# Attention value path in layer 0: the probability-times-V product moved from split hi/lo fp32r operands to plain fp32 operands, with its buffers, semaphores and waits reworked

A Trainium2 kernel in raw Bass, reviewed for correctness before it was run.

## The reference

~~~python
import numpy as np
import jax
import jax.numpy as jnp
def _softmax(x, axis=-1):
    return jax.nn.softmax(x, axis=axis)
def _gelu(x):
    return jax.nn.gelu(x, approximate=True)
def _silu(x):
    return jax.nn.silu(x)
def _sigmoid(x):
    return jax.nn.sigmoid(x)
def _layernorm(x, axis=-1, eps=1e-05):
    m = jnp.mean(x, axis=axis, keepdims=True)
    v = jnp.var(x, axis=axis, keepdims=True)
    return (x - m) / jnp.sqrt(v + eps)
def _scatter_add(tgt, idx, src, axis=0):
    return tgt.at[idx].add(src)
def _segment_sum(src, seg, n):
    return jax.ops.segment_sum(src, seg, n)
kernel_name = 'mk_seq_preln_d2_jaxref_r8_ee6dfa'
def setup_inputs(seed: int=0):
    np.random.seed(seed)
    _w = jnp.asarray
    def _L0_attn_setup():
        import jax, jax.numpy as jnp
        import numpy as np
        EMB = 256
        HEADS = 16
        G = 2
        HEAD_DIM = EMB // HEADS
        KV = HEADS // G
        B = 2
        S = 256
        def compute_rope(x):
            D = x.shape[2]
            half = D // 2
            inv_freq = 1.0 / 10000.0 ** (jnp.arange(0, half, dtype=jnp.float32) * 2.0 / D)
            pos = jnp.arange(x.shape[1], dtype=jnp.float32)
            ang = pos[:, None] * inv_freq[None, :]
            cos = jnp.concatenate([jnp.cos(ang), jnp.cos(ang)], axis=-1)[None, :, :, None]
            sin = jnp.concatenate([jnp.sin(ang), jnp.sin(ang)], axis=-1)[None, :, :, None]
            x1, x2 = (x[:, :, :half], x[:, :, half:])
            rot = jnp.concatenate([-x2, x1], axis=2)
            return x * cos + rot * sin
        key = jax.random.key(seed)
        ks = jax.random.split(key, 5)
        sc = 0.02
        return {'x': jax.random.normal(ks[0], (B, S, EMB), dtype=jnp.float32), 'W_Q': jax.random.normal(ks[1], (EMB, EMB), dtype=jnp.float32) * sc, 'W_K': jax.random.normal(ks[2], (EMB // G, EMB), dtype=jnp.float32) * sc, 'W_V': jax.random.normal(ks[3], (EMB // G, EMB), dtype=jnp.float32) * sc, 'W_O': jax.random.normal(ks[4], (EMB, EMB), dtype=jnp.float32) * sc}
    _L0_attn_in = _L0_attn_setup()
    def _L0_ffn_setup():
        import jax, jax.numpy as jnp
        import numpy as np
        E = 8
        K = 2
        DIM = 256
        INTER = 176
        N_SHARED = 2
        STD = 0.02
        key = jax.random.key(seed)
        ks = jax.random.split(key, 9)
        B, S = (2, 256)
        return {'x': jax.random.normal(ks[0], (B, S, DIM), dtype=jnp.float32), 'gate_w': jax.random.normal(ks[1], (E, DIM), dtype=jnp.float32) * STD, 'router_bias': jnp.zeros((E,), dtype=jnp.float32), 'W1': jax.random.normal(ks[2], (E, DIM, INTER), dtype=jnp.float32) * STD, 'W3': jax.random.normal(ks[3], (E, DIM, INTER), dtype=jnp.float32) * STD, 'W2': jax.random.normal(ks[4], (E, INTER, DIM), dtype=jnp.float32) * STD, 'sw1': jax.random.normal(ks[5], (N_SHARED * INTER, DIM), dtype=jnp.float32) * STD, 'sw3': jax.random.normal(ks[6], (N_SHARED * INTER, DIM), dtype=jnp.float32) * STD, 'sw2': jax.random.normal(ks[7], (DIM, N_SHARED * INTER), dtype=jnp.float32) * STD}
    _L0_ffn_in = _L0_ffn_setup()
    def _L1_attn_setup():
        import jax, jax.numpy as jnp
        import numpy as np
        ROPE_THETA = 10000.0
        def rope(t, rot_dim):
            S = t.shape[-2]
            half = rot_dim // 2
            inv_freq = 1.0 / ROPE_THETA ** (jnp.arange(0, rot_dim, 2, dtype=jnp.float32) / rot_dim)
            freqs = jnp.arange(S, dtype=jnp.float32)[:, None] * inv_freq[None, :]
            freqs = jnp.repeat(freqs, 2, axis=-1)
            cos, sin = (jnp.cos(freqs), jnp.sin(freqs))
            t_rot, t_pass = (t[..., :rot_dim], t[..., rot_dim:])
            x = t_rot.reshape(*t_rot.shape[:-1], half, 2)
            rh = jnp.stack([-x[..., 1], x[..., 0]], axis=-1).reshape(t_rot.shape)
            t_rot = t_rot * cos + rh * sin
            return jnp.concatenate([t_rot, t_pass], axis=-1)
        def feature_map(x):
            norm = jnp.sqrt(jnp.sum(x * x, axis=-1, keepdims=True))
            return x / jnp.maximum(norm, 1e-12)
        key = jax.random.key(seed)
        kx, kwi, kwo = jax.random.split(key, 3)
        B, S, D = (8, 512, 256)
        scale = 0.02
        return {'X': jax.random.normal(kx, (B, S, D), dtype=jnp.float32), 'W_in': jax.random.normal(kwi, (3 * D, D), dtype=jnp.float32) * scale, 'b_in': jnp.zeros((3 * D,), dtype=jnp.float32), 'W_out': jax.random.normal(kwo, (D, D), dtype=jnp.float32) * scale, 'b_out': jnp.zeros((D,), dtype=jnp.float32)}
    _L1_attn_in = _L1_attn_setup()
    def _L1_ffn_setup():
        import jax, jax.numpy as jnp
        import numpy as np
        EPS = 1e-08
        def _quantize(w):
            gamma = jnp.mean(jnp.abs(w))
            return jnp.clip(jnp.round(w / (gamma + EPS)), -1.0, 1.0)
        def _bitlinear(x, w):
            return jnp.matmul(x, _quantize(w).T)
        key = jax.random.key(seed)
        k1, k2, k3, k4 = jax.random.split(key, 4)
        d, h = (256, 704)
        x = jax.random.normal(k1, (4, 256, d), dtype=jnp.float32)
        w1 = jax.random.normal(k2, (h, d), dtype=jnp.float32)
        w2 = jax.random.normal(k3, (h, d), dtype=jnp.float32)
        w3 = jax.random.normal(k4, (d, h), dtype=jnp.float32)
        return {'x': x, 'w1': w1, 'w2': w2, 'w3': w3}
    _L1_ffn_in = _L1_ffn_setup()
    _d = {'L0_attn_x': _L0_attn_in['x'], 'L0_attn_W_Q': _L0_attn_in['W_Q'], 'L0_attn_W_K': _L0_attn_in['W_K'], 'L0_attn_W_V': _L0_attn_in['W_V'], 'L0_attn_W_O': _L0_attn_in['W_O'], 'L0_ffn_gate_w': _L0_ffn_in['gate_w'], 'L0_ffn_router_bias': _L0_ffn_in['router_bias'], 'L0_ffn_W1': _L0_ffn_in['W1'], 'L0_ffn_W3': _L0_ffn_in['W3'], 'L0_ffn_W2': _L0_ffn_in['W2'], 'L0_ffn_sw1': _L0_ffn_in['sw1'], 'L0_ffn_sw3': _L0_ffn_in['sw3'], 'L0_ffn_sw2': _L0_ffn_in['sw2'], 'L1_attn_W_in': _L1_attn_in['W_in'], 'L1_attn_b_in': _L1_attn_in['b_in'], 'L1_attn_W_out': _L1_attn_in['W_out'], 'L1_attn_b_out': _L1_attn_in['b_out'], 'L1_ffn_w1': _L1_ffn_in['w1'], 'L1_ffn_w2': _L1_ffn_in['w2'], 'L1_ffn_w3': _L1_ffn_in['w3']}
    _x0 = _d['L0_attn_x']
    _d['L0_attn_x'] = jax.random.normal(jax.random.fold_in(jax.random.key(seed), 1), (8, 256, 256), dtype=_x0.dtype)
    del _x0
    return _d
def reference(L0_attn_x, L0_attn_W_Q, L0_attn_W_K, L0_attn_W_V, L0_attn_W_O, L0_ffn_gate_w, L0_ffn_router_bias, L0_ffn_W1, L0_ffn_W3, L0_ffn_W2, L0_ffn_sw1, L0_ffn_sw3, L0_ffn_sw2, L1_attn_W_in, L1_attn_b_in, L1_attn_W_out, L1_attn_b_out, L1_ffn_w1, L1_ffn_w2, L1_ffn_w3):
    def _L0_attn_ref(x, W_Q, W_K, W_V, W_O):
        import jax, jax.numpy as jnp
        import numpy as np
        EMB = 256
        HEADS = 16
        G = 2
        HEAD_DIM = EMB // HEADS
        KV = HEADS // G
        B = 2
        S = 256
        def compute_rope(x):
            D = x.shape[2]
            half = D // 2
            inv_freq = 1.0 / 10000.0 ** (jnp.arange(0, half, dtype=jnp.float32) * 2.0 / D)
            pos = jnp.arange(x.shape[1], dtype=jnp.float32)
            ang = pos[:, None] * inv_freq[None, :]
            cos = jnp.concatenate([jnp.cos(ang), jnp.cos(ang)], axis=-1)[None, :, :, None]
            sin = jnp.concatenate([jnp.sin(ang), jnp.sin(ang)], axis=-1)[None, :, :, None]
            x1, x2 = (x[:, :, :half], x[:, :, half:])
            rot = jnp.concatenate([-x2, x1], axis=2)
            return x * cos + rot * sin
        Bsz, Sl, E = x.shape
        q = (x @ W_Q.T).reshape(Bsz, Sl, HEAD_DIM, HEADS)
        k = (x @ W_K.T).reshape(Bsz, Sl, HEAD_DIM, KV)
        v = (x @ W_V.T).reshape(Bsz, Sl, HEAD_DIM, KV)
        q = compute_rope(q)
        k = compute_rope(k)
        q = q.reshape(Bsz, Sl, HEAD_DIM, KV, G)
        scores = jnp.einsum('bsdkg,btdk->bkgst', q, k) / jnp.sqrt(jnp.float32(E))
        w = jax.nn.softmax(scores, axis=-1)
        ctx = jnp.einsum('bkgst,btdk->bkgsd', w, v)
        ctx = ctx.reshape(Bsz, HEADS, Sl, HEAD_DIM).transpose(0, 2, 1, 3).reshape(Bsz, Sl, E)
        return ctx @ W_O.T
    def _L0_ffn_ref(x, gate_w, router_bias, W1, W3, W2, sw1, sw3, sw2):
        import jax, jax.numpy as jnp
        import numpy as np
        E = 8
        K = 2
        DIM = 256
        INTER = 176
        N_SHARED = 2
        STD = 0.02
        B, S, D = x.shape
        X = x.reshape(-1, D)
        T = X.shape[0]
        logits = jnp.einsum('td,ed->te', X, gate_w)
        scores = jax.nn.sigmoid(logits)
        sel = scores + router_bias[None, :]
        _, idx = jax.lax.top_k(sel, K)
        w = jnp.take_along_axis(scores, idx, axis=1)
        w = w / jnp.clip(jnp.sum(w, axis=-1, keepdims=True), 1e-12)
        gate_full = jnp.zeros((T, E), dtype=w.dtype).at[jnp.arange(T)[:, None], idx].set(w)
        h1 = jnp.einsum('td,edh->eth', X, W1)
        h3 = jnp.einsum('td,edh->eth', X, W3)
        y = jnp.einsum('eth,ehd->etd', jax.nn.silu(h1) * h3, W2)
        out = jnp.einsum('etd,te->td', y, gate_full)
        shared = jnp.einsum('th,dh->td', jax.nn.silu(jnp.einsum('td,hd->th', X, sw1)) * jnp.einsum('td,hd->th', X, sw3), sw2)
        out = out + shared
        return out.reshape(B, S, D)
    def _L1_attn_ref(X, W_in, b_in, W_out, b_out):
        import jax, jax.numpy as jnp
        import numpy as np
        ROPE_THETA = 10000.0
        def rope(t, rot_dim):
            S = t.shape[-2]
            half = rot_dim // 2
            inv_freq = 1.0 / ROPE_THETA ** (jnp.arange(0, rot_dim, 2, dtype=jnp.float32) / rot_dim)
            freqs = jnp.arange(S, dtype=jnp.float32)[:, None] * inv_freq[None, :]
            freqs = jnp.repeat(freqs, 2, axis=-1)
            cos, sin = (jnp.cos(freqs), jnp.sin(freqs))
            t_rot, t_pass = (t[..., :rot_dim], t[..., rot_dim:])
            x = t_rot.reshape(*t_rot.shape[:-1], half, 2)
            rh = jnp.stack([-x[..., 1], x[..., 0]], axis=-1).reshape(t_rot.shape)
            t_rot = t_rot * cos + rh * sin
            return jnp.concatenate([t_rot, t_pass], axis=-1)
        def feature_map(x):
            norm = jnp.sqrt(jnp.sum(x * x, axis=-1, keepdims=True))
            return x / jnp.maximum(norm, 1e-12)
        D = X.shape[-1]
        QKV = jnp.einsum('bsd,ed->bse', X, W_in) + b_in
        Q, K, V = jnp.split(QKV, 3, axis=-1)
        rot_dim = D // 2
        Q = rope(Q, rot_dim)
        K = rope(K, rot_dim)
        A = jnp.sum(feature_map(K) * V, axis=-2)
        Y = A[:, None, :] * Q
        Y = jnp.einsum('bsd,ed->bse', Y, W_out) + b_out
        return Y + X
    def _L1_ffn_ref(x, w1, w2, w3):
        import jax, jax.numpy as jnp
        import numpy as np
        EPS = 1e-08
        def _quantize(w):
            gamma = jnp.mean(jnp.abs(w))
            return jnp.clip(jnp.round(w / (gamma + EPS)), -1.0, 1.0)
        def _bitlinear(x, w):
            return jnp.matmul(x, _quantize(w).T)
        x1 = _bitlinear(x, w1)
        x2 = _bitlinear(x, w2)
        hidden = jax.nn.sigmoid(x1) * x2
        return _bitlinear(hidden, w3)
    x = L0_attn_x
    x = x + _L0_attn_ref(_layernorm(x, axis=-1), L0_attn_W_Q, L0_attn_W_K, L0_attn_W_V, L0_attn_W_O)
    x = x + _L0_ffn_ref(_layernorm(x, axis=-1), L0_ffn_gate_w, L0_ffn_router_bias, L0_ffn_W1, L0_ffn_W3, L0_ffn_W2, L0_ffn_sw1, L0_ffn_sw3, L0_ffn_sw2)
    x = x + _L1_attn_ref(_layernorm(x, axis=-1), L1_attn_W_in, L1_attn_b_in, L1_attn_W_out, L1_attn_b_out)
    x = x + _L1_ffn_ref(_layernorm(x, axis=-1), L1_ffn_w1, L1_ffn_w2, L1_ffn_w3)
    return x
_drawn_inputs = setup_inputs
def setup_inputs(seed=0):
    import zlib
    import numpy as np
    out = dict(_drawn_inputs(seed))
    spreads = {'L0_ffn_router_bias': (0.0, 0.585),
     'L1_attn_b_in': (0.0, 0.1),
     'L1_attn_b_out': (0.0, 0.1)}
    factors = {'L0_attn_W_Q': 8.0,
     'L0_attn_W_K': 8.0,
     'L0_attn_W_V': 5.375,
     'L0_attn_W_O': 5.39,
     'L0_ffn_gate_w': 4.187,
     'L0_ffn_W1': 3.399,
     'L0_ffn_W3': 3.362,
     'L0_ffn_W2': 3.356}
    for name, (base, spread) in spreads.items():
        noise = np.random.default_rng([zlib.crc32(name.encode()), seed]).standard_normal(out[name].shape)
        drawn = base * np.exp(spread * noise) if base else spread * noise
        out[name] = jnp.asarray(drawn.astype(out[name].dtype))
    for name, factor in factors.items():
        out[name] = (out[name] * factor).astype(out[name].dtype)
    return out
~~~

## The kernel before

This version passed the check below.

Parts that the change does not touch are left out, as marked.

~~~python
from contextlib import ExitStack
import numpy as np
import concourse.bass as bass
from concourse import mybir
F32 = mybir.dt.float32
F32R = mybir.dt.float32r
U32 = mybir.dt.uint32
ALU = mybir.AluOpType
ACT = mybir.ActivationFunctionType
AX = mybir.AxisListType
P = 128
D = 256
KD = D // P
BATCHES = 8
S = 256
NT = S // P
HEADS, KV, G, DH = 16, 8, 2, 16
EXPERTS, INTER, SHARED = 8, 176, 2
GROUPS = SHARED + EXPERTS
HID = GROUPS * INTER
CHUNKS = -(-HID // P)
FFN_HID = 704
FGROUPS = FFN_HID // INTER
FCHUNKS = -(-FFN_HID // P)
PAIR = 2 * INTER
W13 = GROUPS * PAIR + EXPERTS
LN_EPS = 1e-5
NORM_EPS2 = 1e-24
QUANT_EPS = 1e-8
O_QKV = 0
O_WO = O_QKV + KD * (D + 2 * P)
O_W13 = O_WO + KD * D
O_W2 = O_W13 + KD * W13
O_WIN = O_W2 + CHUNKS * D
O_WOUT = O_WIN + KD * 3 * D
WCOLS = O_WOUT + KD * D
PIECES = 8
PW = -(-(WCOLS - O_W13) // PIECES)
WCUTS = [0, O_W13] + [min(O_W13 + PW * (n + 1), WCOLS) for n in range(PIECES)]
TW = KD * FFN_HID
STAGE = max(PW, FCHUNKS * D, TW, O_W13)
SLOTS = 3
T_LAG, W_LAG = 1, 3
FT_LAG, FW_LAG = 0, 2
S_LAG, P_LAG = 2, 3
XCOPY_AT = 2
SCHED = "000001010110101101101101" + "111011111" + "11111111110"
ZSTEP = P
ZHALF = 3 * P + 2 * DH
ZCOLS = 2 * ZHALF + DH
# ... lines 51 to 57 left out
def build(nc, x, wpack, tern1, tern2, tern3, rbias, b_in, b_out, rope0, rope1, eye, out):
    ctx = ExitStack()
    with ctx:
        def sb(name, cols, dt=F32, where=ctx):
            return where.enter_context(nc.sbuf_tensor(name, [P, cols], dt))
        def sem(name):
            return ctx.enter_context(nc.semaphore(name))
# ... lines 65 to 83 left out
        nmax = [sb(f"nmax{i}", NT) for i in range(2)]
        rsum = sb("rsum", NT * HEADS)
        b_st = sb("b_st", NT * 6)
        b_mv = sb("b_mv", NT * 2)
# ... lines 88 to 94 left out
        r_idf = sb("r_idf", 8)
        r_m = sb("r_m", EXPERTS)
        r_sum = sb("r_sum", 4)
        gate = sb("gate", EXPERTS)
        ssq = sb("ssq", NT)
        ssm = sb("ssm", NT)
        krn = sb("krn", NT)
        asum = sb("asum", 3)
        thr = sb("thr", 3 * 2)
        xA = sb("xA", NT * D)
        qT = sb("qT", 8 * S, F32R)
        kT = sb("kT", 4 * S, F32R)
        z_hi = sb("z_hi", NT * ZCOLS, F32R)
        z_lo = sb("z_lo", NT * ZCOLS, F32R)
        with ExitStack() as early:
            ahT_hi = sb("ahT_hi", NT * D, F32R, early)
            ahT_lo = sb("ahT_lo", NT * D, F32R, early)
            hA = sb("hA", NT * D, F32, early)
            t1A = sb("t1A", 384, F32, early)
            t2A = sb("t2A", 384, F32, early)
            qs = sb("qs", 1024, F32R, early)
            ks = sb("ks", 512, F32R, early)
        cT_hi = sb("cT_hi", NT * D, F32R)
        cT_lo = sb("cT_lo", NT * D, F32R)
        pr = [sb(f"pr{i}", NT * S) for i in range(2)]
        pT_hi = [sb(f"pT_hi{i}", NT * S, F32R) for i in range(2)]
        pT_lo = [sb(f"pT_lo{i}", NT * S, F32R) for i in range(2)]
        with ExitStack() as prep:
            stage = [sb(f"stage{i}", STAGE, F32, prep) for i in range(SLOTS)]
        xB = sb("xB", NT * D)
        hB = sb("hB", NT * D)
        bhT_hi = sb("bhT_hi", NT * D, F32R)
        bhT_lo = sb("bhT_lo", NT * D, F32R)
        hid = sb("hid", HID)
        th = [sb(f"th{i}", INTER) for i in range(2)]
        up = [sb(f"up{i}", INTER) for i in range(2)]
        with ExitStack() as attn1:
            rt1, rt2, sq = (sb(n, 2 * P, F32, attn1) for n in ("rt1", "rt2", "sq"))
        hdT_hi = [sb(f"hdT_hi{i}", 512, F32R) for i in range(2)]
        hdT_lo = [sb(f"hdT_lo{i}", 512, F32R) for i in range(2)]
        bank = [ctx.enter_context(nc.psum_tensor(f"bank{i}", [P, 512], F32)) for i in range(8)]
        bS, bPT, bC = bank[0:2], bank[2], bank[3]
        bG, bTB, bY = bank[4:6], bank[6], bank[7]
        bHT = [bTB, bG[1]]
# ... lines 139 to 143 left out
        x_b = x.rearrange("b (t p) d -> b p t d", p=P)
        out_b = out.rearrange("b (t p) d -> b p t d", p=P)
        def W(part, at, k, width, a, b):
            return part[:, at + k * width + a:at + k * width + b]
        block = ctx.enter_context(nc.Block())
        stage_in = [sem(f"stage_in{i}") for i in range(SLOTS)]
        consts_in, x_in, xB_free = sem("consts_in"), sem("x_in"), sem("xB_free")
        setup_pool, zeros_ready = sem("setup_pool"), sem("zeros_ready")
        split_hi, split_lo = sem("split_hi"), sem("split_lo")
        abs_sum, abs_total, tern_done, quant_chain = sem("abs_sum"), sem("abs_total"), sem("tern_done"), sem("quant_chain")
        a_chain, a_mv_r, a_ve_r, a_rstd_r, a_h_r = (sem(f"a_{n}") for n in ("chain", "mv_r", "ve_r", "rstd_r", "h_r"))
        a_hps, a_hhi, a_hlo, a_pool = sem("a_hps"), sem("a_hhi"), sem("a_hlo"), sem("a_pool")
        a_qkv, a_raw, a_rope, a_zhi, a_zlo, a_sthi, a_stlo = (
            sem(f"a_{n}") for n in ("qkv", "raw", "rope", "zhi", "zlo", "sthi", "stlo"))
        a_stT, a_stev_act, a_stev_dve = sem("a_stT"), sem("a_stev_act"), sem("a_stev_dve")
        a_score, a_nmax, a_exp, a_rrec, a_rT, a_rcopy, a_ctx = (sem(f"a_{n}") for n in ("score", "nmax", "exp", "rrec", "rT", "rcopy", "ctx"))
        a_pps, a_phi, a_plo, a_pv = (sem(f"a_{n}") for n in ("pps", "phi", "plo", "pv"))
        a_chi, a_clo, a_wo, a_xmid = (sem(f"a_{n}") for n in ("chi", "clo", "wo", "xmid"))
        b_chain, b_xcopy, b_mv_r, b_ve_r, b_rstd_r, b_h_r = (sem(f"b_{n}") for n in ("chain", "xcopy", "mv_r", "ve_r", "rstd_r", "h_r"))
        b_hps, b_hhi, b_hlo = sem("b_hps"), sem("b_hhi"), sem("b_hlo")
        b_grp, b_route, b_gate, b_th, b_up, b_silu, b_hid = (sem(f"b_{n}") for n in ("grp", "route", "gate", "th", "up", "silu", "hid"))
        b_tps, b_thi, b_tlo, b_down, b_res1 = (sem(f"b_{n}") for n in ("tps", "thi", "tlo", "down", "res1"))
        b_qkv, b_qkvev, b_pool, b_rope, b_ssq, b_ssm, b_krn, b_kv, b_A, b_y = (
            sem(f"b_{n}") for n in ("qkv", "qkvev", "pool", "rope", "ssq", "ssm", "krn", "kv", "A", "y"))
        b_attn, b_hb, b_res, b_res2, b_fin = (sem(f"b_{n}") for n in ("attn", "hb", "res", "res2", "fin"))
        def at(b, per, k):
            return b * per + k
        NLN = 3
        NM, NF = NT * GROUPS, NT * FGROUPS
        NG = NM + NF
        TQ, FQ = -(-CHUNKS // 4), -(-FCHUNKS // 4)
        NQ = NT * (TQ + FQ)
# ... lines 176 to 182 left out
        MLP_SLOTS = NM + W_LAG + 1
        FFN_SLOTS = NF + FW_LAG + 1
        LN1_EARLY = GROUPS + W_LAG + 1
        NT_B = (NLN + 1) * NT
        A_SLOTS = 6 + HEADS + P_LAG + 5
        B_SLOTS = MLP_SLOTS + 9 + FFN_SLOTS
        PREP_SLOTS = PIECES + 4
        A_BEHIND = a_schedule(B_SLOTS, A_SLOTS)
        def together(first, second, n_first, n_second, behind):
            done = 0
            for i in range(n_first):
                next(first)
                for _ in range(behind[i]):
                    next(second)
                    done += 1
            assert done == n_second and not list(first) and not list(second), (len(list(first)), len(list(second)))
        def program(eng, prepare, stream_a, stream_b):
            together(stream_a(0), prepare(), A_SLOTS, PREP_SLOTS, [1 if i < PREP_SLOTS else 0 for i in range(A_SLOTS)])
# ... lines 201 to 204 left out
        def hT_bank(k):
            return bG[k] if k < NT else bHT[k % NT]
        def vview(ps, u):
            a = D + P + u * 4 * DH
            return ps[:, a:a + 4 * DH].rearrange("p (v d) -> p v d", d=DH)
        def zview(z, t, u):
            first, step = 1 + u * (ZHALF // DH), ZSTEP // DH
            return z[:, t * ZCOLS:(t + 1) * ZCOLS].rearrange("p (c d) -> p c d", d=DH)[:, first:first + 3 * step + 1:step, :]
        def stack_dst(j, t):
            dst = qT if j < 2 else kT
            a = 4 * j if j < 2 else 0
            return dst[:, :].rearrange("p (k n) -> p k n", n=S)[:, a:a + 4, t * P:(t + 1) * P]
        q4 = qs[:, :].rearrange("p (h s d) -> p h s d", s=4, d=DH)
        k4 = ks[:, :].rearrange("p (h s d) -> p h s d", s=4, d=DH)
        q1 = t1A[:, 0:D].rearrange("p (h o d) -> p h o d", o=1, d=DH).broadcast_to([P, HEADS, 2, DH])
        k1 = t1A[:, D:D + P].rearrange("p (h o d) -> p h o d", o=1, d=DH).broadcast_to([P, KV, 2, DH])
        raw = hA[:, 0:384]
        qk_all = hid[:, 0:NT * 2 * D].rearrange("p (t u n) -> p t u n", t=NT, u=2)
        kv = hid[:, NT * 2 * D:NT * 3 * D].rearrange("p (t n) -> p t n", t=NT)
# ... lines 224 to 253 left out
        def _(pool):
# ... lines 255 to 277 left out
            def rope_a(b, t):
                pool.wait_ge(a_raw, at(b, NT, t + 1))
                t1 = t1A[:, :].rearrange("p (h e j) -> p h e j", e=2, j=8)
                t2 = t2A[:, :].rearrange("p (h e j) -> p h e j", e=2, j=8)
                cosb = cosr[:, 0, t].rearrange("p h (o j) -> p h o j", o=1).broadcast_to([P, 24, 2, 8])
                rotate(raw.rearrange("p (h e j) -> p h e j", e=2, j=8), t1, t2, t1, cosb, cosr[:, 1, t],
                       a_pool, at(b, NT, t + 1)).then_inc(a_rope, 1)
            def stack_lo(b, t):
                pool.wait_ge(a_sthi, at(b, NT, t + 1))
                nc.gpsimd.tensor_tensor(q4[:, :, 2:4, :], q1, q4[:, :, 0:2, :].bitcast(F32), ALU.subtract)
                nc.gpsimd.tensor_tensor(k4[:, :, 1:4:2, :], k1, k4[:, :, 0:4:2, :].bitcast(F32), ALU.subtract).then_inc(a_stlo, 1)
            def stream_a(b):
                rstd(a_mv, a_ve, a_rstd, a_mv_r, a_ve_r, a_rstd_r, at(b, NT, NT), at(b, 1, 1))
# ... lines 291 to 294 left out
                stack_lo(b, 0)
                pool.wait_ge(a_stlo, at(b, NT, 1))
                rope_a(b, 1)
                yield
                stack_lo(b, 1)
                yield
                yield
                for _ in range(HEADS + P_LAG + 2):
                    yield
                for t in range(NT):
# ... lines 305 to 359 left out
        def _(act):
            def prepare():
                for n in range(PREP_SLOTS):
                    if n <= PIECES:
                        a, b = WCUTS[n], WCUTS[n + 1]
                        act.wait_ge(stage_in[n % SLOTS], 16 * (n // SLOTS + 1))
                        nc.scalar.activation(w_hi[:, a:b], stage[n % SLOTS][:, 0:b - a], ACT.Copy).then_inc(split_hi, 1)
                    yield
            def split_h(ps, dst, s_ps, n_ps, s_hi):
                act.wait_ge(s_ps, n_ps)
                nc.scalar.activation(dst, ps, ACT.Copy).then_inc(s_hi, 1)
            def project_a(b, t):
                act.wait_ge(a_qkv, at(b, NT, t + 1))
                for u in range(2):
                    ins = nc.scalar.activation(zview(z_hi, t, u), vview(bS[t], u), ACT.Copy)
                nc.scalar.activation(raw, bS[t][:, 0:384], ACT.Copy).then_inc(a_raw, 1)
            def stack_hi(b, t):
                act.wait_ge(a_rope, at(b, NT, t + 1))
                nc.scalar.activation(q4[:, :, 0:2, :], q1, ACT.Copy)
                nc.scalar.activation(k4[:, :, 0:4:2, :], k1, ACT.Copy).then_inc(a_sthi, 1)
            def stack_copy(b, t):
                for j in range(3):
                    n = 3 * t + j
                    if n % 2 == 0:
                        act.wait_ge(a_stT, at(b, 3 * NT, n + 1))
                        nc.scalar.activation(stack_dst(j, t), v2(bPT, 4), ACT.Copy).then_inc(a_stev_act, 1)
            def stream_a(b):
                yield
                split_h(bPT[:, :], ahT_hi[:, :], a_hps, at(b, 1, 1), a_hhi)
                yield
                project_a(b, 0)
                yield
                stack_hi(b, 0)
                project_a(b, 1)
                yield
                stack_copy(b, 0)
                stack_hi(b, 1)
                yield
                stack_copy(b, 1)
                yield
                for i in range(HEADS + P_LAG):
                    if S_LAG <= i < HEADS + S_LAG:
                        h = i - S_LAG
                        if h >= 2:
                            act.wait_ge(a_pv, at(b, HEADS, h - 1))
                        split_h(bPT[:, :], pT_hi[h % 2][:, :], a_pps, at(b, HEADS, h + 1), a_phi)
                    if i < HEADS:
                        h = i
                        act.wait_ge(a_nmax, at(b, HEADS, h + 1))
                        for st in range(NT):
                            ins = nc.scalar.activation(pr[h % 2][:, st * S:(st + 1) * S], bS[h % 2][:, st * S:(st + 1) * S], ACT.Exp,
                                                       bias=nmax[h % 2][:, st:st + 1], accum_out=rsum[:, st * HEADS + head_of(h):st * HEADS + head_of(h) + 1])
                        ins.then_inc(a_exp, 1)
                    yield
                split_h(bPT[:, :], pr[1][:, :], a_rT, at(b, 1, 1), a_rcopy)
                yield
                split_h(pr[0][:, :], cT_hi[:, :], a_ctx, at(b, 1, 1), a_chi)
                yield
                yield
# ... lines 419 to 422 left out
            def down(b, m, cols):
                if m >= 2:
                    act.wait_ge(b_down, at(b, NQ, m - 1))
                split_h(bTB[:, 0:cols], hdT_hi[m % 2][:, 0:cols], b_tps, at(b, NQ, m + 1), b_thi)
            def hT_b(b, k):
                t = k % NT
                split_h(hT_bank(k)[:, 0:D], bhT_hi[:, t * D:(t + 1) * D], b_hps, at(b, NT_B, k + 1), b_hhi)
            def stream_b(b):
                for s in range(MLP_SLOTS):
                    if s < NM:
# ... lines 433 to 442 left out
                        half = 0.5 if gi < SHARED else gate[:, gi - SHARED:gi - SHARED + 1]
                        nc.scalar.activation(up[s % 2][:, :], g[:, INTER:PAIR], ACT.Copy, scale=half).then_inc(b_th, 1)
                    for t, q in sets_at(HID, s, T_LAG):
                        down(b, t * TQ + q, P * len(chunks_of(HID, q)))
                    if s == XCOPY_AT:
                        act.wait_ge(a_xmid, at(b, NT, NT))
                        act.wait_ge(xB_free, at(b, 16, 16))
                        nc.scalar.activation(xB[:, :], xA[:, :], ACT.Copy).then_inc(b_xcopy, 1)
                    if s == LN1_EARLY + 2:
                        hT_b(b, 2)
# ... lines 453 to 475 left out
        def _(dve):
            A_LINKS = 2 * NT
            B_LINKS = (NLN - 1) * NT + NT * 11
            links = {"a": 0, "b": 0}
            chain = {"a": a_chain, "b": b_chain}
            def link(s, b, per, ins):
                links[s] += 1
                ins.then_inc(chain[s], 1)
                dve.wait_ge(chain[s], at(b, per, links[s]))
            def hold():
                nc.vector.memset(fence[:, 0:1], 0.0)
            def lnk(b, ins):
                link("b", b, B_LINKS, ins)
            def prepare():
                for n in range(PIECES + 1):
                    a, b = WCUTS[n], WCUTS[n + 1]
                    dve.wait_ge(split_hi, n + 1)
                    nc.vector.tensor_tensor(w_lo[:, a:b], stage[n % SLOTS][:, 0:b - a], w_hi[:, a:b].bitcast(F32),
                                            ALU.subtract).then_inc(split_lo, 1)
                    yield
                for j, w in enumerate((TW, TW, FCHUNKS * D)):
# ... lines 497 to 510 left out
                for j in range(3):
                    src = stage[(PIECES + 1 + j) % SLOTS]
                    for k in range(KD if j < 2 else 1):
# ... lines 514 to 523 left out
                        nc.vector.scalar_tensor_tensor(out=d, in0=s, scalar=thr[:, j:j + 1], in1=d.bitcast(F32), op0=ALU.is_gt,
                                                       op1=ALU.subtract).then_inc(tern_done, 1)
                yield
            def stats(s, b, per, xt, st, mv, s_mv, tiles):
                for t in tiles:
                    links[s] += 1
                    nc.vector.bn_stats(st[:, 6 * t:6 * t + 6], xt[:, t, :]).then_inc(chain[s], 1)
                dve.wait_ge(chain[s], at(b, per, links[s]))
                hold()
                for t in tiles:
                    nc.vector.bn_aggr(mv[:, 2 * t:2 * t + 2], st[:, 6 * t:6 * t + 6]).then_inc(s_mv, 1)
            def normalise(xt, ht, mv, rs, s_rs, n, s_h, t):
                dve.wait_ge(s_rs, n)
                nc.vector.tensor_scalar(ht[:, t, :], xt[:, t, :], mv[:, 2 * t:2 * t + 1], rs[:, t:t + 1],
                                        ALU.subtract, ALU.mult).then_inc(s_h, 1)
            def split_l(ps, hi, dst, s_hi, n_hi, s_lo):
                dve.wait_ge(s_hi, n_hi)
                nc.vector.tensor_tensor(dst, ps, hi.bitcast(F32), ALU.subtract).then_inc(s_lo, 1)
            def project_a(b, t):
                dve.wait_ge(a_raw, at(b, NT, t + 1))
                for u in range(2):
                    ins = nc.vector.tensor_tensor(zview(z_lo, t, u), vview(bS[t], u), zview(z_hi, t, u).bitcast(F32), ALU.subtract)
                ins.then_inc(a_zlo, 1)
            def stack_copy(b, t):
                for j in range(3):
                    n = 3 * t + j
                    if n % 2 == 1:
                        dve.wait_ge(a_stT, at(b, 3 * NT, n + 1))
                        nc.vector.tensor_copy(stack_dst(j, t), v2(bC, 4)).then_inc(a_stev_dve, 1)
            def stream_a(b):
                links["a"] = 0
                dve.wait_ge(x_in, at(b, 16, 16))
                stats("a", b, A_LINKS, xA_t, a_st, a_mv, a_mv_r, range(NT))
                for t in range(NT):
                    normalise(xA_t, hA_t, a_mv, a_rstd, a_rstd_r, at(b, 1, 1), a_h_r, t)
                yield
                split_l(bPT[:, :], ahT_hi[:, :], ahT_lo[:, :], a_hhi, at(b, 1, 1), a_hlo)
                yield
                project_a(b, 0)
                yield
                project_a(b, 1)
                yield
                stack_copy(b, 0)
                yield
                stack_copy(b, 1)
                yield
                for i in range(HEADS + P_LAG):
                    if i < HEADS:
                        dve.wait_ge(a_score, at(b, HEADS, i + 1))
                        nc.vector.tensor_reduce(nmax[i % 2][:, :], v2(bS[i % 2], NT), AX.X, ALU.max, negate=True).then_inc(a_nmax, 1)
                    if S_LAG <= i < HEADS + S_LAG:
                        h = i - S_LAG
                        split_l(bPT[:, :], pT_hi[h % 2][:, :], pT_lo[h % 2][:, :], a_phi, at(b, HEADS, h + 1), a_plo)
                    if i == HEADS:
                        dve.wait_ge(a_exp, at(b, HEADS, HEADS))
                        nc.vector.reciprocal(rsum[:, :], rsum[:, :]).then_inc(a_rrec, 1)
                        dve.wait_ge(a_rrec, at(b, 2, 1))
                        nc.vector.tensor_copy(pr[0][:, :].rearrange("p (h d) -> p h d", d=DH),
                                              rsum[:, :].rearrange("p (h o) -> p h o", o=1).broadcast_to([P, NT * HEADS, DH])).then_inc(a_rrec, 1)
                    yield
                dve.wait_ge(a_rcopy, at(b, 1, 1))
                dve.wait_ge(a_pv, at(b, HEADS, HEADS))
                nc.vector.tensor_tensor(pr[0][:, :], bC[:, :], pr[1][:, :], ALU.mult).then_inc(a_ctx, 1)
                yield
                split_l(pr[0][:, :], cT_hi[:, :], cT_lo[:, :], a_chi, at(b, 1, 1), a_clo)
                yield
                for t in range(NT):
                    dve.wait_ge(a_wo, at(b, NT, t + 1))
                    nc.vector.tensor_tensor(xA_t[:, t, :], bS[t][:, 0:D], xA_t[:, t, :], ALU.add).then_inc(a_xmid, 1)
                dve.wait_ge(a_xmid, at(b, NT, NT))
                stats("a", b, A_LINKS, xA_t, b_st, b_mv, b_mv_r, range(NT))
# ... lines 595 to 618 left out
            def down(b, m, cols):
                split_l(bTB[:, 0:cols], hdT_hi[m % 2][:, 0:cols], hdT_lo[m % 2][:, 0:cols], b_thi, at(b, NQ, m + 1), b_tlo)
            def stats_b(b, tiles):
                stats("b", b, B_LINKS, xB_t, b_st, b_mv, b_mv_r, tiles)
            def norm_b(b, n, t, x=xB_t):
                normalise(x, hB_t, b_mv, b_rstd, b_rstd_r, at(b, NLN * NT, n * NT + t + 1), b_h_r, t)
            def hT_b(b, k):
                t = k % NT
                split_l(hT_bank(k)[:, 0:D], bhT_hi[:, t * D:(t + 1) * D], bhT_lo[:, t * D:(t + 1) * D], b_hhi, at(b, NT_B, k + 1), b_hlo)
            def bias_qkv(b, t):
                dve.wait_ge(b_qkv, at(b, NT, t + 1))
# ... lines 630 to 704 left out
                    if s < NF:
                        dve.wait_ge(b_th, at(b, NG, NM + s + 1))
                        nc.vector.scalar_tensor_tensor(out=hid[:, s * INTER:(s + 1) * INTER], in0=th[s % 2][:, :], scalar=1.0,
                                                       in1=bG[s % 2][:, INTER:PAIR], op0=ALU.add, op1=ALU.mult).then_inc(b_hid, 1)
                    for t, q in sets_at(FFN_HID, s, FW_LAG):
                        if q == FQ - 1:
                            dve.wait_ge(b_down, at(b, NQ, NT * TQ + (t + 1) * FQ))
                            nc.vector.scalar_tensor_tensor(out=xB_t[:, t, :], in0=bY[:, 0:D], scalar=0.5, in1=xB_t[:, t, :],
                                                           op0=ALU.mult, op1=ALU.add).then_inc(b_fin, 1)
                    for t, q in sets_at(FFN_HID, s, FT_LAG):
                        down(b, NT * TQ + t * FQ + q, P * len(chunks_of(FFN_HID, q)))
                    yield
            nc.vector.memset(z_hi[:, :].bitcast(F32), 0.0).then_inc(zeros_ready, 1)
            nc.vector.memset(z_lo[:, :].bitcast(F32), 0.0).then_inc(zeros_ready, 1)
            dve.wait_ge(zeros_ready, 2)
            program(dve, prepare, stream_a, stream_b)
            assert links["a"] == A_LINKS and links["b"] == B_LINKS, links
        @block.tensor
        def _(pe):
            def prepare():
                for _ in range(PIECES + 2):
                    yield
                pe.wait_ge(abs_sum, 3)
                nc.tensor.matmul(bY[:, 0:3], ones[:, :], asum[:, :], start=True, stop=True).then_inc(abs_total, 1)
                yield
                yield
            def exact(ps, hi, lo, at_, width, a, b_, kn):
                for k in range(kn):
                    nc.tensor.matmul(ps, hi(k), W(w_hi, at_, k, width, a, b_), start=k == 0, stop=False)
                    nc.tensor.matmul(ps, hi(k), W(w_lo, at_, k, width, a, b_), start=False, stop=False)
                    ins = nc.tensor.matmul(ps, lo(k), W(w_hi, at_, k, width, a, b_), start=False, stop=k == kn - 1)
                return ins
            def tr(dst, src, s_done, last):
                ins = nc.tensor.transpose(dst, src, ident[:, :])
                if last:
                    ins.then_inc(s_done, 1)
            def hT(buf, t):
                return lambda k: buf[:, (t * KD + k) * P:(t * KD + k + 1) * P]
            def stacks(b, t):
                pe.wait_ge(a_stlo, at(b, NT, t + 1))
                for j in range(3):
                    n = 3 * t + j
                    dst = (bPT, bC)[n % 2]
                    if n >= 2:
                        pe.wait_ge((a_stev_act, a_stev_dve)[n % 2], at(b, 3, n // 2))
                    for i in range(4):
                        src = qs if j < 2 else ks
                        c = (4 * j if j < 2 else 0) + i
                        tr(dst[:, i * P:(i + 1) * P], src[:, c * P:(c + 1) * P].bitcast(F32), a_stT, i == 3)
            def stream_a(b):
                yield
                for t in range(NT):
                    pe.wait_ge(a_h_r, at(b, NT, t + 1))
                    for k in range(KD):
                        tr(bPT[:, (t * KD + k) * P:(t * KD + k + 1) * P], hA_t[:, t, k * P:(k + 1) * P], a_hps, t == NT - 1 and k == KD - 1)
                yield
                pe.wait_ge(a_hlo, at(b, 1, 1))
                for t in range(NT):
                    exact(bS[t][:, :], hT(ahT_hi, t), hT(ahT_lo, t), O_QKV, D + 2 * P, 0, D + 2 * P, KD).then_inc(a_qkv, 1)
                    yield
                for t in range(NT):
                    stacks(b, t)
                    yield
                pe.wait_ge(a_stev_act, at(b, 3, 3))
                pe.wait_ge(a_stev_dve, at(b, 3, 3))
                pe.wait_ge(a_zlo, at(b, NT, NT))
                for i in range(HEADS + P_LAG):
                    if i < HEADS:
                        h = i
                        blk, half = h // 2, h % 2
                        if h >= 2:
                            pe.wait_ge(a_exp, at(b, HEADS, h - 1))
                        for st in range(NT):
                            ins = nc.tensor.matmul(bS[half][:, st * S:(st + 1) * S],
                                                   qT[64 * half:64 * half + 64, blk * S + st * P:blk * S + (st + 1) * P],
                                                   kT[64 * half:64 * half + 64, (blk // 2) * S:(blk // 2 + 1) * S],
                                                   start=True, stop=True)
                        ins.then_inc(a_score, 1)
                    if S_LAG <= i < HEADS + S_LAG:
                        h = i - S_LAG
                        pe.wait_ge(a_exp, at(b, HEADS, h + 1))
                        if h >= 1:
                            pe.wait_ge(a_plo, at(b, HEADS, h))
                        for tc in range(NT):
                            for st in range(NT):
                                tr(bPT[:, (tc * NT + st) * P:(tc * NT + st + 1) * P],
                                   pr[h % 2][:, st * S + tc * P:st * S + (tc + 1) * P], a_pps, tc == NT - 1 and st == NT - 1)
                    if i >= P_LAG:
                        h = i - P_LAG
                        first, last = h % 8 == 0, h % 8 == 7
                        pe.wait_ge(a_plo, at(b, HEADS, h + 1))
                        if h == HEADS - 1:
                            pe.wait_ge(a_rrec, at(b, 2, 2))
                            for u in range(2):
                                for t in range(NT):
                                    tr(bPT[:, (u * NT + t) * P:(u * NT + t + 1) * P],
                                       pr[0][:, t * D + u * P:t * D + (u + 1) * P], a_rT, u == 1 and t == NT - 1)
                        dst = bC[:, (h // 8) * S:(h // 8 + 1) * S]
                        for tc in range(NT):
                            a = tc * ZCOLS + zwindow(head_of(h))
                            hi = pT_hi[h % 2][:, tc * S:(tc + 1) * S]
                            lo = pT_lo[h % 2][:, tc * S:(tc + 1) * S]
                            nc.tensor.matmul(dst, z_hi[:, a:a + P], hi, start=first and tc == 0, stop=False)
                            nc.tensor.matmul(dst, z_lo[:, a:a + P], hi, start=False, stop=False)
                            ins = nc.tensor.matmul(dst, z_hi[:, a:a + P], lo, start=False, stop=last and tc == NT - 1)
                        ins.then_inc(a_pv, 1)
                    yield
                yield
                yield
                pe.wait_ge(a_clo, at(b, 1, 1))
                for t in range(NT):
                    def cT(buf):
                        return lambda k: buf[:, k * S + t * P:k * S + (t + 1) * P]
                    exact(bS[t][:, 0:D], cT(cT_hi), cT(cT_lo), O_WO, D, 0, D, KD).then_inc(a_wo, 1)
                yield
                yield
                if not isinstance(b, int):
# ... lines 822 to 826 left out
            def hT_b(b, k, src, ready, n_ready):
                t = k % NT
                pe.wait_ge(ready, n_ready)
                if t == 0 and k > 0:
                    pe.wait_ge(*tb_left)
                for j in range(KD):
                    tr(hT_bank(k)[:, j * P:(j + 1) * P], src[:, j * P:(j + 1) * P], b_hps, j == KD - 1)
                if t == 0 and k > 0:
                    tb_left[:] = [b_hlo, at(b, NT_B, k + 1)]
            def normed_T(b, n, t, k):
                hT_b(b, k, hB_t[:, t, :], b_h_r, at(b, NLN * NT, n * NT + t + 1))
            def down_T(b, m, q, n_hid, need, first=0):
                pe.wait_ge(b_hid, need)
                if m > 0:
# ... lines 841 to 843 left out
                for i, (c, rows) in enumerate(cs):
                    tr(bTB[0:rows, i * P:(i + 1) * P], hid[:, first + c * P:first + c * P + rows], b_tps, i == len(cs) - 1)
            def down_mm(b, m, q, n_hid, ternary):
                cs = chunks_of(n_hid, q)
                n_c = -(-n_hid // P)
                pe.wait_ge(b_tlo, at(b, NQ, m + 1))
                for i, (c, rows) in enumerate(cs):
                    hi = hdT_hi[m % 2][0:rows, i * P:(i + 1) * P]
                    lo = hdT_lo[m % 2][0:rows, i * P:(i + 1) * P]
                    y = bY[:, 0:D]
                    if ternary:
                        w = w3q[0:rows, c * D:(c + 1) * D]
                        nc.tensor.matmul(y, hi, w, start=c == 0, stop=False)
                        ins = nc.tensor.matmul(y, lo, w, start=False, stop=c == n_c - 1)
                    else:
                        wh, wl = (p[0:rows, O_W2 + c * D:O_W2 + (c + 1) * D] for p in (w_hi, w_lo))
                        nc.tensor.matmul(y, hi, wh, start=c == 0, stop=False)
                        nc.tensor.matmul(y, hi, wl, start=False, stop=False)
                        ins = nc.tensor.matmul(y, lo, wh, start=False, stop=c == n_c - 1)
                ins.then_inc(b_down, 1)
            def mlp(b, n_hid, slots, g0, q0, ternary):
                n, nq = n_hid // INTER, -(-(-(-n_hid // P)) // 4)
                for s in range(slots):
                    if s == 1:
                        pe.wait_ge(b_hlo, at(b, NT_B, 8 if ternary else 2))
                    if s < NT * n:
                        t, gi = s // n, s % n
                        if s >= 2:
                            if ternary:
                                pe.wait_ge(b_hid, at(b, NG, g0 + s - 1))
                            else:
                                pe.wait_ge(b_silu, at(b, NM, s - 1))
                        dst = bG[s % 2]
                        if ternary:
                            for k in range(KD):
                                w = w12q[:, (k * FGROUPS + gi) * PAIR:(k * FGROUPS + gi + 1) * PAIR]
                                nc.tensor.matmul(dst[:, 0:PAIR], hT(bhT_hi, t)(k), w, start=k == 0, stop=False)
                                ins = nc.tensor.matmul(dst[:, 0:PAIR], hT(bhT_lo, t)(k), w, start=False, stop=k == KD - 1)
                        else:
                            a = group_start(gi)
                            w = PAIR + (EXPERTS if gi == 0 else 0)
                            ins = exact(dst[:, 0:w], hT(bhT_hi, t), hT(bhT_lo, t), O_W13, W13, a, a + w, KD)
                        ins.then_inc(b_grp, 1)
                    if not ternary and s == slots - 1:
                        project_b(b, 0)
                    for t, q in sets_at(n_hid, s, FW_LAG if ternary else W_LAG):
                        if q == 0 and t > 0:
                            pe.wait_ge(b_fin if ternary else b_res1, at(b, NT, t))
                        down_mm(b, q0 + t * nq + q, q, n_hid, ternary)
                    for t, q in sets_at(n_hid, s, FT_LAG if ternary else T_LAG):
                        down_T(b, q0 + t * nq + q, q, n_hid, at(b, NG, g0 + t * n + groups_for(n_hid, q)),
                               t * n_hid if ternary else 0)
                    if not ternary and s == LN1_EARLY + 2:
                        normed_T(b, 1, 0, 2)
                    yield
# ... lines 899 to 983 left out
def kernel(**inputs):
# ... lines 985 to 1003 left out
    args = [nc.dram_tensor(f"in_{n}", a.shape, mybir.dt.from_np(a.dtype), kind="ExternalInput").ap()
            for n, a in arrays.items()]
    out = nc.dram_tensor("out_y", (BATCHES, S, D), F32, kind="ExternalOutput").ap()
# ... lines 1007 to 1010 left out
~~~

## The change

The change computes P·V in layer-0 attention as one plain fp32 matmul per key tile instead of three fp32r matmuls on hi/lo halves. V goes into a single zero-padded tile `z`, and the transposed probabilities go into a two-deep `pT`, both written by the ScalarE copy out of PSUM. VectorE drops its two low-half subtractions (`project_a` and the per-head `split_l`), and `a_pT` and `a_raw` take over the waits that `a_plo` and `a_zlo` used to serve. The aim is less VectorE work and less SBUF at equal or better precision.

~~~diff
--- before.py
+++ after.py
@@ -103,10 +103,9 @@
         thr = sb("thr", 3 * 2)
         xA = sb("xA", NT * D)
         qT = sb("qT", 8 * S, F32R)
         kT = sb("kT", 4 * S, F32R)
-        z_hi = sb("z_hi", NT * ZCOLS, F32R)
-        z_lo = sb("z_lo", NT * ZCOLS, F32R)
+        z = sb("z", NT * ZCOLS)
         with ExitStack() as early:
             ahT_hi = sb("ahT_hi", NT * D, F32R, early)
             ahT_lo = sb("ahT_lo", NT * D, F32R, early)
             hA = sb("hA", NT * D, F32, early)
@@ -116,10 +115,9 @@
             ks = sb("ks", 512, F32R, early)
         cT_hi = sb("cT_hi", NT * D, F32R)
         cT_lo = sb("cT_lo", NT * D, F32R)
         pr = [sb(f"pr{i}", NT * S) for i in range(2)]
-        pT_hi = [sb(f"pT_hi{i}", NT * S, F32R) for i in range(2)]
-        pT_lo = [sb(f"pT_lo{i}", NT * S, F32R) for i in range(2)]
+        pT = [sb(f"pT{i}", NT * S) for i in range(2)]
         with ExitStack() as prep:
             stage = [sb(f"stage{i}", STAGE, F32, prep) for i in range(SLOTS)]
         xB = sb("xB", NT * D)
         hB = sb("hB", NT * D)
@@ -152,13 +150,12 @@
         split_hi, split_lo = sem("split_hi"), sem("split_lo")
         abs_sum, abs_total, tern_done, quant_chain = sem("abs_sum"), sem("abs_total"), sem("tern_done"), sem("quant_chain")
         a_chain, a_mv_r, a_ve_r, a_rstd_r, a_h_r = (sem(f"a_{n}") for n in ("chain", "mv_r", "ve_r", "rstd_r", "h_r"))
         a_hps, a_hhi, a_hlo, a_pool = sem("a_hps"), sem("a_hhi"), sem("a_hlo"), sem("a_pool")
-        a_qkv, a_raw, a_rope, a_zhi, a_zlo, a_sthi, a_stlo = (
-            sem(f"a_{n}") for n in ("qkv", "raw", "rope", "zhi", "zlo", "sthi", "stlo"))
+        a_qkv, a_raw, a_rope, a_sthi, a_stlo = (sem(f"a_{n}") for n in ("qkv", "raw", "rope", "sthi", "stlo"))
         a_stT, a_stev_act, a_stev_dve = sem("a_stT"), sem("a_stev_act"), sem("a_stev_dve")
         a_score, a_nmax, a_exp, a_rrec, a_rT, a_rcopy, a_ctx = (sem(f"a_{n}") for n in ("score", "nmax", "exp", "rrec", "rT", "rcopy", "ctx"))
-        a_pps, a_phi, a_plo, a_pv = (sem(f"a_{n}") for n in ("pps", "phi", "plo", "pv"))
+        a_pps, a_pT, a_pv = (sem(f"a_{n}") for n in ("pps", "pT", "pv"))
         a_chi, a_clo, a_wo, a_xmid = (sem(f"a_{n}") for n in ("chi", "clo", "wo", "xmid"))
         b_chain, b_xcopy, b_mv_r, b_ve_r, b_rstd_r, b_h_r = (sem(f"b_{n}") for n in ("chain", "xcopy", "mv_r", "ve_r", "rstd_r", "h_r"))
         b_hps, b_hhi, b_hlo = sem("b_hps"), sem("b_hhi"), sem("b_hlo")
         b_grp, b_route, b_gate, b_th, b_up, b_silu, b_hid = (sem(f"b_{n}") for n in ("grp", "route", "gate", "th", "up", "silu", "hid"))
@@ -370,9 +367,9 @@
                 nc.scalar.activation(dst, ps, ACT.Copy).then_inc(s_hi, 1)
             def project_a(b, t):
                 act.wait_ge(a_qkv, at(b, NT, t + 1))
                 for u in range(2):
-                    ins = nc.scalar.activation(zview(z_hi, t, u), vview(bS[t], u), ACT.Copy)
+                    nc.scalar.activation(zview(z, t, u), vview(bS[t], u), ACT.Copy)
                 nc.scalar.activation(raw, bS[t][:, 0:384], ACT.Copy).then_inc(a_raw, 1)
             def stack_hi(b, t):
                 act.wait_ge(a_rope, at(b, NT, t + 1))
                 nc.scalar.activation(q4[:, :, 0:2, :], q1, ACT.Copy)
@@ -401,9 +398,9 @@
                     if S_LAG <= i < HEADS + S_LAG:
                         h = i - S_LAG
                         if h >= 2:
                             act.wait_ge(a_pv, at(b, HEADS, h - 1))
-                        split_h(bPT[:, :], pT_hi[h % 2][:, :], a_pps, at(b, HEADS, h + 1), a_phi)
+                        split_h(bPT[:, :], pT[h % 2][:, :], a_pps, at(b, HEADS, h + 1), a_pT)
                     if i < HEADS:
                         h = i
                         act.wait_ge(a_nmax, at(b, HEADS, h + 1))
                         for st in range(NT):
@@ -538,13 +535,8 @@
                                         ALU.subtract, ALU.mult).then_inc(s_h, 1)
             def split_l(ps, hi, dst, s_hi, n_hi, s_lo):
                 dve.wait_ge(s_hi, n_hi)
                 nc.vector.tensor_tensor(dst, ps, hi.bitcast(F32), ALU.subtract).then_inc(s_lo, 1)
-            def project_a(b, t):
-                dve.wait_ge(a_raw, at(b, NT, t + 1))
-                for u in range(2):
-                    ins = nc.vector.tensor_tensor(zview(z_lo, t, u), vview(bS[t], u), zview(z_hi, t, u).bitcast(F32), ALU.subtract)
-                ins.then_inc(a_zlo, 1)
             def stack_copy(b, t):
                 for j in range(3):
                     n = 3 * t + j
                     if n % 2 == 1:
@@ -558,11 +550,9 @@
                     normalise(xA_t, hA_t, a_mv, a_rstd, a_rstd_r, at(b, 1, 1), a_h_r, t)
                 yield
                 split_l(bPT[:, :], ahT_hi[:, :], ahT_lo[:, :], a_hhi, at(b, 1, 1), a_hlo)
                 yield
-                project_a(b, 0)
-                yield
-                project_a(b, 1)
+                yield
                 yield
                 stack_copy(b, 0)
                 yield
                 stack_copy(b, 1)
@@ -570,14 +560,12 @@
                 for i in range(HEADS + P_LAG):
                     if i < HEADS:
                         dve.wait_ge(a_score, at(b, HEADS, i + 1))
                         nc.vector.tensor_reduce(nmax[i % 2][:, :], v2(bS[i % 2], NT), AX.X, ALU.max, negate=True).then_inc(a_nmax, 1)
-                    if S_LAG <= i < HEADS + S_LAG:
-                        h = i - S_LAG
-                        split_l(bPT[:, :], pT_hi[h % 2][:, :], pT_lo[h % 2][:, :], a_phi, at(b, HEADS, h + 1), a_plo)
                     if i == HEADS:
                         dve.wait_ge(a_exp, at(b, HEADS, HEADS))
                         nc.vector.reciprocal(rsum[:, :], rsum[:, :]).then_inc(a_rrec, 1)
+                        dve.wait_ge(a_pT, at(b, HEADS, HEADS - 1))
                         dve.wait_ge(a_rrec, at(b, 2, 1))
                         nc.vector.tensor_copy(pr[0][:, :].rearrange("p (h d) -> p h d", d=DH),
                                               rsum[:, :].rearrange("p (h o) -> p h o", o=1).broadcast_to([P, NT * HEADS, DH])).then_inc(a_rrec, 1)
                     yield
@@ -713,11 +701,10 @@
                                                            op0=ALU.mult, op1=ALU.add).then_inc(b_fin, 1)
                     for t, q in sets_at(FFN_HID, s, FT_LAG):
                         down(b, NT * TQ + t * FQ + q, P * len(chunks_of(FFN_HID, q)))
                     yield
-            nc.vector.memset(z_hi[:, :].bitcast(F32), 0.0).then_inc(zeros_ready, 1)
-            nc.vector.memset(z_lo[:, :].bitcast(F32), 0.0).then_inc(zeros_ready, 1)
-            dve.wait_ge(zeros_ready, 2)
+            nc.vector.memset(z[:, :], 0.0).then_inc(zeros_ready, 1)
+            dve.wait_ge(zeros_ready, 1)
             program(dve, prepare, stream_a, stream_b)
             assert links["a"] == A_LINKS and links["b"] == B_LINKS, links
         @block.tensor
         def _(pe):
@@ -766,9 +753,9 @@
                     stacks(b, t)
                     yield
                 pe.wait_ge(a_stev_act, at(b, 3, 3))
                 pe.wait_ge(a_stev_dve, at(b, 3, 3))
-                pe.wait_ge(a_zlo, at(b, NT, NT))
+                pe.wait_ge(a_raw, at(b, NT, NT))
                 for i in range(HEADS + P_LAG):
                     if i < HEADS:
                         h = i
                         blk, half = h // 2, h % 2
@@ -783,17 +770,17 @@
                     if S_LAG <= i < HEADS + S_LAG:
                         h = i - S_LAG
                         pe.wait_ge(a_exp, at(b, HEADS, h + 1))
                         if h >= 1:
-                            pe.wait_ge(a_plo, at(b, HEADS, h))
+                            pe.wait_ge(a_pT, at(b, HEADS, h))
                         for tc in range(NT):
                             for st in range(NT):
                                 tr(bPT[:, (tc * NT + st) * P:(tc * NT + st + 1) * P],
                                    pr[h % 2][:, st * S + tc * P:st * S + (tc + 1) * P], a_pps, tc == NT - 1 and st == NT - 1)
                     if i >= P_LAG:
                         h = i - P_LAG
                         first, last = h % 8 == 0, h % 8 == 7
-                        pe.wait_ge(a_plo, at(b, HEADS, h + 1))
+                        pe.wait_ge(a_pT, at(b, HEADS, h + 1))
                         if h == HEADS - 1:
                             pe.wait_ge(a_rrec, at(b, 2, 2))
                             for u in range(2):
                                 for t in range(NT):
@@ -801,13 +788,10 @@
                                        pr[0][:, t * D + u * P:t * D + (u + 1) * P], a_rT, u == 1 and t == NT - 1)
                         dst = bC[:, (h // 8) * S:(h // 8 + 1) * S]
                         for tc in range(NT):
                             a = tc * ZCOLS + zwindow(head_of(h))
-                            hi = pT_hi[h % 2][:, tc * S:(tc + 1) * S]
-                            lo = pT_lo[h % 2][:, tc * S:(tc + 1) * S]
-                            nc.tensor.matmul(dst, z_hi[:, a:a + P], hi, start=first and tc == 0, stop=False)
-                            nc.tensor.matmul(dst, z_lo[:, a:a + P], hi, start=False, stop=False)
-                            ins = nc.tensor.matmul(dst, z_hi[:, a:a + P], lo, start=False, stop=last and tc == NT - 1)
+                            ins = nc.tensor.matmul(dst, z[:, a:a + P], pT[h % 2][:, tc * S:(tc + 1) * S],
+                                                   start=first and tc == 0, stop=last and tc == NT - 1)
                         ins.then_inc(a_pv, 1)
                     yield
                 yield
                 yield
~~~

## The check

The check is the build for the chip, then a run in the instruction-level simulator with its race detector on. The run must end, and the outputs must be finite and agree with the reference within bounds. The ways it can end:

A. it passes
B. a data race: two accesses to the same memory (SBUF, PSUM or DRAM) that nothing orders, a PSUM bank conflict among them
C. a semaphore race: a wait that different increments can meet, or an increment or clear that is not ordered with a wait and can change what the wait sees
D. deadlock or hang: instructions wait on each other for ever, whether the build finds the cycle, the simulator stops, or the run times out
E. NaN or inf turns up in an output or on the way
F. wrong values: finite, but they differ from the reference by more than the check allows
G. a read of memory that was never written or still holds another tile's data, or an access out of bounds
H. the build refuses the kernel: no space, an operand or instruction that the hardware rules do not allow, or a check of the builder such as low-precision accumulation
I. the chip stops the program with an error

## The review, before the run

**SBUF placement (least trusted).** `sb` enters a scoped `nc.sbuf_tensor`, and `with ExitStack() as early:` closes before `cT_hi` is allocated. The tiles allocated next therefore reuse the bytes of `early`, while the `early` tiles stay in use for every batch.

Offsets in fp32 columns from the start of `early`:
- `ahT_hi` 0–512, `ahT_lo` 512–1024, `hA` 1024–1536
- `t1A` 1536–1920, `t2A` 1920–2304
- `qs` 2304–3328, `ks` 3328–3840

Before the change, the tiles allocated next were `cT_hi`, `cT_lo`, two `pr`, two `pT_hi` and two `pT_lo`. That is 8 × 512 = 4096 columns, which covers all 3840. Only later-phase tiles of stream A shared bytes with `early`, and stream A's own chain orders those. `stage`, and then `xB`, started at 4096.

After the change there are six such tiles, 3072 columns in all. `stage0` now starts at 3072. It is 1586 columns wide (`PW` = ceil(12688 / 8)), so it covers 3072–4658. That includes the last 256 columns of `qs` and all of `ks`. Once `prep` closes, `xB` takes 3072–3584 and `hB` 3584–4096, over the same bytes.

Does anything order these accesses?
- `program` runs `together(stream_a(0), prepare(), ...)`, so weight staging overlaps batch 0's attention.
- ACT issues `stack_hi(0)`, which writes `ks` and `qs`, in stream-A slot 3. Prepare step 3 follows it and reads piece 3 from `stage[3 % 3]`, which is `stage0`.
- The DMA that refills `stage0` can depend only on piece 0 having been split. Nothing shown ties it to `a_rope`, `a_sthi`, `a_stlo` or PE's `stacks`.
- The DMA write and the ACT and Pool writes to `ks` are therefore unordered, and so are PE's transposes of `ks`.
- Later, ACT's `xB` copy and VectorE's `hB` normalise in stream B share bytes with `qs`/`ks` of the next batch in stream A. The two streams are meant to overlap, and no semaphore covers that pair.

The simulator's race detector should report this. Without the detector, weights and Q/K stacks would be corrupted.

**bPT.** PE writes it and ACT copies it. PE waits `a_pT` ≥ h before head h, and ≥ 16 before the `rsum` transposes. VectorE no longer reads it in the head loop. Safe.

**pT.** ACT rewrites slot h%2 after `a_pv` ≥ h−1, so head h−2 has been consumed. Safe.

**pr[0].** VectorE overwrites it at `i == HEADS`. The removed `split_l` used to wait for head 14 there. The new `dve.wait_ge(a_pT, at(b, HEADS, HEADS - 1))` is count 15, so head 14 has been transposed and copied. Safe. It needs only ACT and PE work of step 16, so it adds no cycle.

**z.** Both `zview` copies precede `raw` on ACT, and `a_raw` is on the last. The old VectorE reader relied on the same in-order completion. PE waits for `a_raw` at 2 per batch. The next batch's write follows `a_qkv`, which PE issues after its last PV. Safe.

**Zero fill.** One memset gives one increment, and `dve.wait_ge(zeros_ready, 1)` matches. VectorE reaches `a_h_r` only afterwards, which orders ACT's writes. Safe unless an unseen line still waits for 2.

**bS, nmax, bC.** `a_exp` ≥ h−1 guards reuse of `bS` and `nmax`. `a_stev_dve`, `a_pv` and `a_clo` guard `bC`. Unchanged.

**Counts.** `a_pT` gets 16 increments per batch and `a_raw` gets 2, all from ACT. No wait can be met by a foreign increment.

**Matmul rules and accumulation.** Both operands are fp32, as in the `ones`/`asum` matmul. Output is 256 columns in one bank. Head 8's `start` falls after the first half is complete. By the Trainium skill's page "PSUM — Partial Sum Buffer", it clears written-bits and not data. Safe.

**Numerics and space.** fp32 is no worse than the three-term split. `z` is fully zeroed, and the SBUF total shrinks.

Chances: A 6%, B 84%, C 1%, D 2%, E 2%, F 3%, G 1%, H 1%, I 0%.

Forecast: B.

## The result

The version failed with a data race.

~~~text
RaceCondition: Single-core race (core 0)
WRITE(qs) without proper synchronization with prior op WRITE(stage0) that updates stage_in0 to 32, but this WRITE only waited on stage_in0 >= 16. The prior op is SDMA packets on HWDGE queue of SP (qSPDynamicHW) engines 0,1,2,3,4,5,6,7,8,9,10,11,12,13,14,15 (#10 on engine 0).
Prior Instruction I-63 :  SP DMACopy wait:S[split_lo]>=1 out=[dt.float32@stage0_set:[[1586, 128], [1, 1586]]] in=[dt.float32@in_wpack_set+4708:[[14224, 128], [1, 1586]]] queue=qSPDynamicHW mode=Copy oob_is_err=True cce_op=AluOpType.bypass single_packet=False ant_dge_precooked=True  update:S[stage_in0]+=16
Current Instruction I-446 : ACT Activation wait:S[a_rope]>=1 out=[dt.float32r@qs_set:[[1024, 128], [64, 16], [1, 32]]] in=[dt.float32@t1A_set:[[384, 128], [16, 16], [0, 2], [1, 16]], 0, 1, 0] func=ActivationFunctionType.Copy 
~~~

## The repair

A later version passed the same check. Against the failing version:

~~~diff
--- before.py
+++ after.py
@@ -99,26 +99,26 @@
         ssq = sb("ssq", NT)
         ssm = sb("ssm", NT)
         krn = sb("krn", NT)
         asum = sb("asum", 3)
         thr = sb("thr", 3 * 2)
         xA = sb("xA", NT * D)
         qT = sb("qT", 8 * S, F32R)
         kT = sb("kT", 4 * S, F32R)
         z = sb("z", NT * ZCOLS)
+        qs = sb("qs", 1024, F32R)
+        ks = sb("ks", 512, F32R)
         with ExitStack() as early:
             ahT_hi = sb("ahT_hi", NT * D, F32R, early)
             ahT_lo = sb("ahT_lo", NT * D, F32R, early)
             hA = sb("hA", NT * D, F32, early)
             t1A = sb("t1A", 384, F32, early)
             t2A = sb("t2A", 384, F32, early)
-            qs = sb("qs", 1024, F32R, early)
-            ks = sb("ks", 512, F32R, early)
         cT_hi = sb("cT_hi", NT * D, F32R)
         cT_lo = sb("cT_lo", NT * D, F32R)
         pr = [sb(f"pr{i}", NT * S) for i in range(2)]
         pT = [sb(f"pT{i}", NT * S) for i in range(2)]
         with ExitStack() as prep:
             stage = [sb(f"stage{i}", STAGE, F32, prep) for i in range(SLOTS)]
         xB = sb("xB", NT * D)
         hB = sb("hB", NT * D)
         bhT_hi = sb("bhT_hi", NT * D, F32R)
~~~

## Which parts matter

Each of these was run through the same check:

- only the part of the repair at lines 108 to 108 (from `with ExitStack() as early:`) of the failing version: was refused by the build ("ValueError: Tensor name 'qs' already used (TensorDebugInfo(tensor_name='qs', format='NC', shape=VecI64([128, 1024]))) /   line 993, in kernel: build(nc, *args, out) /   line 116, in build: qs = sb("qs", 1024, F32R, early)")

## Why

**The lines.** `sb` enters each `nc.sbuf_tensor` into an `ExitStack`. `with ExitStack() as early:` closes before `cT_hi = sb("cT_hi", NT * D, F32R)`, so the tiles allocated after it take the bytes of `early` again. The `early` tiles stay in use for every batch, so this is safe only where the code orders the two users.

**The arithmetic,** in fp32 columns from the start of `early`: `ahT_hi` 0–512, `ahT_lo` 512–1024, `hA` 1024–1536, `t1A` 1536–1920, `t2A` 1920–2304, `qs` 2304–3328, `ks` 3328–3840.

Before the change, eight tiles of 512 columns followed: `cT_hi`, `cT_lo`, two `pr`, two `pT_hi` and two `pT_lo`. They filled 0–4096 and covered all of `early`. All of them belong to stream A, and `stage` began at 4096.

The change removed two of these tiles: `pT = [sb(f"pT{i}", NT * S) for i in range(2)]` replaces four. The six that remain end at 3072. `stage0` is `STAGE` = 1586 columns wide and now lies at 3072–4658, over `qs` columns 768–1023 and all of `ks`.

**The order of events.**
- The DMA in the report reads `in_wpack` from column 4708, which is 1536 + 2 × 1586 = `WCUTS[3]`. It is piece 3, staged in `stage[3 % 3]`. The only wait printed on it is `split_lo>=1`, so once SP reaches it, it may run as soon as piece 0 is split. It raises `stage_in0` from 16 to 32.
- On ACT, `together` runs stream-A slot i and then prepare step i. Slot 3 (slots counted from 0) holds `stack_hi(b, 0)`. The wait for `stage_in0` ≥ 32 is in prepare step 3, which comes after it. When ACT writes `qs` it has seen only the 16 from prepare step 0, and `a_rope` says nothing about the DMA.
- The first `stack_hi` copy writes columns 64h to 64h+31 for h = 0 to 15. The blocks h = 12 to 15 start at column 768 or later, so they lie inside `stage0`.

That gives the message: WRITE(qs) against WRITE(stage0), with `stage_in0` at 16 where 32 was needed.

**The repair.** It moves `qs` and `ks` in front of `early`, so nothing reuses their bytes. `early` then ends at 2304, and the six stream-A tiles still reach 3072. `stage0`, and later `xB`, start past every `early` tile. This cures the fault, because the two writers no longer share memory; no check is silenced. The price is 1536 columns per partition held permanently. Between `kT` and `stage` the layout still takes 1696 + 1536 + 3072 = 6304 columns, against 3392 + 4096 = 7488 before the change.

Both parts of the repair are needed. By the code, the removal alone would leave `qs` and `ks` undefined; that was not run. The added lines alone were refused by the build, because `qs` was then declared twice. That run says nothing about the race, and no part of the repair was shown to be idle.

The rest of the change has no part in this fault, and the repair leaves it as it was: the plain fp32 matmuls, `a_pT`, `a_raw` in place of `a_zlo`, and the added wait before the `pr[0]` copy. `z` lies before `early`, so its smaller size moves everything after it by the same amount.

**Not settled.** The report names one pair. Races on `ks`, with the Pool writes or with the PE transposes were not run. By the same arithmetic, `xB` (3072–3584) and `hB` (3584–4096) also lay over `qs` and `ks`, but no run shows that collision. A dummy tile to keep the old 4096 columns, or extra waits on the staging DMA, were not run.

## On a chip

It could go wrong there too, by the code: a DMA that lands between ACT's copy and PE's transposes would put weights over the stacked Q columns of blocks 12 to 15, and an early one would have its staged weights overwritten by ACT before they are split. The Trainium skill's page "Trainium Architecture — The Big Picture" calls unsynchronised concurrent access to the same memory a real hazard. No chip run is shown.

## The review in hindsight

The forecast and the cause were both right. The step that decided it was adding up the tiles allocated after `early`: "After the change there are six such tiles, 3072 columns in all. `stage0` now starts at 3072." Matching ACT's slot 3 with prepare step 3 then showed that `stack_hi` comes before the wait for the refilled `stage0`. The statement that the refill "can depend only on piece 0 having been split" agrees with `split_lo>=1` in the report.

At least one statement goes further than the evidence. For `xB` and `hB` against the next batch's `qs` and `ks`, the review says "no semaphore covers that pair". The shared bytes follow from the arithmetic, but that absence was not shown by the printed code or by any run.

The review leads with `ks`, while the report names only `qs`; both were listed as overlapping.

## What to carry to other kernels

When tiles are placed by nested scopes that close while the tiles are still in use, deleting or shrinking a later tile can change which tiles share bytes. Recompute the offsets after such a change, and for each new pair of overlapping tiles find the semaphore that orders their users. A staging buffer filled by DMA ahead of time is a dangerous neighbour: here its refill waited only for its own previous contents to be consumed. A tile whose life crosses phases is better allocated outside the reused scope, as the passing version does for `qs` and `ks`.
